# A change to a kernel

A Trainium2 kernel in raw Bass. Each change is traced through the code before it is run; then its result is given, and at the end why.

## The inputs

From the reference program:

~~~python
kernel_name = 'mk_flamingo_gated_d2_seqx_r2_4098f0'
~~~

The reference program's inputs, by name, type and shape:

~~~text
x: float32 [8, 100, 512]
ctx_1024: float32 [8, 722, 512]
mask_Bx1xSxS2_ik0: int32 [8, 1, 100, 722]
g_xattn: float32 [2]
g_ffn: float32 [2]
L0_xattn_w_q: float32 [512, 512]
L0_xattn_b_q: float32 [512]
L0_xattn_w_k: float32 [512, 512]
L0_xattn_b_k: float32 [512]
L0_xattn_w_v: float32 [512, 512]
L0_xattn_b_v: float32 [512]
L0_xattn_w_out: float32 [512, 512]
L0_xattn_b_out: float32 [512]
L0_ffn_gate_w: float32 [512, 64]
L0_ffn_shared_gate_w: float32 [512, 1]
L0_ffn_shared_gate_up_w: float32 [512, 2048]
L0_ffn_shared_down_w: float32 [1024, 512]
L0_ffn_expert_gate_up_w: float32 [64, 512, 512]
L0_ffn_expert_down_w: float32 [64, 256, 512]
L1_xattn_Wq: float32 [512, 512]
L1_xattn_bq: float32 [512]
L1_xattn_Wk: float32 [512, 512]
L1_xattn_bk: float32 [512]
L1_xattn_Wv: float32 [512, 512]
L1_xattn_bv: float32 [512]
L1_xattn_Wo: float32 [512, 512]
L1_xattn_bo: float32 [512]
L1_ffn_gate_w: float32 [512, 8]
L1_ffn_gate_b: float32 [8]
L1_ffn_sh_w1: float32 [512, 2048]
L1_ffn_sh_b1: float32 [2048]
L1_ffn_sh_w2: float32 [2048, 512]
L1_ffn_sh_b2: float32 [512]
L1_ffn_ew1: float32 [8, 512, 2048]
L1_ffn_eb1: float32 [8, 2048]
L1_ffn_ew2: float32 [8, 2048, 512]
L1_ffn_eb2: float32 [8, 512]
~~~

## The kernel

This version passes the check below. Parts that the changes do not touch are left out, as marked.

~~~python
import numpy as np
import concourse.bass as bass
from concourse import mybir
from contextlib import ExitStack
F32 = mybir.dt.float32
F32R = mybir.dt.float32r
I32 = mybir.dt.int32
U32 = mybir.dt.uint32
ALU = mybir.AluOpType
ACT = mybir.ActivationFunctionType
AX = mybir.AxisListType
P = 128
B, S, D = 8, 100, 512
SK = 722
H, DH = 16, 32
DC = D // P
HPC = P // DH
T = B * S
# ... lines 19 to 26 left out
E0, K0, CAP, I0, IS0 = 64, 8, 256, 256, 1024
E1, K1, I1 = 8, 2, 2048
TILES0 = (T * K0 + E0 * P) // P
# ... lines 30 to 36 left out
RING = 6
# ... lines 38 to 41 left out
PARTS = ((0, 0), (0, 1), (1, 0))
# ... lines 43 to 63 left out
def layer_norm(nc, env, loads, inputs=None):
    with ExitStack() as cx:
        def sb(n, s):
            return cx.enter_context(nc.sbuf_tensor(env.name(n), s, F32))
        def sem(n):
            return env.semaphore(n)
# ... lines 70 to 81 left out
        with nc.Block() as block:
# ... lines 83 to 107 left out
            def _(act):
# ... lines 109 to 113 left out
                for t in range(B):
                    act.wait_ge(turned, t + 1)
                    act.activation(xnT[:, :, t * S:(t + 1) * S], pT[t % 2][:, :, :], ACT.Copy).then_inc(copied, 1)
# ... lines 117 to 128 left out
            def _(sp):
                if inputs:
                    x_rows, g_attention, g_ffn = inputs
                    sp.dma_start(env.gate[:, 0:2], g_attention.broadcast_to([P, 2])).then_inc(gate_in, 16)
                    sp.dma_start(env.gate[:, 2:4], g_ffn.broadcast_to([P, 2])).then_inc(gate_in, 16)
# ... lines 134 to 137 left out
def attention(nc, env, layer, masked, w_q, b_q, w_k, b_k, w_v, b_v, w_o, b_o):
    with ExitStack() as cx:
        def sb(n, s, dt=F32):
            return cx.enter_context(nc.sbuf_tensor(env.name(n), s, dt))
        def sem(n):
            return env.semaphore(n)
# ... lines 144 to 150 left out
        NS = len(SPLIT)
        high_ready, low_ready = sem("high_ready"), sem("low_ready")
        with ExitStack() as cq:
# ... lines 154 to 172 left out
            with nc.Block() as block:
                @block.sync
                def _(sp):
                    if ahead:
                        sp.dma_start(bq[:, :], b_q).then_inc(wq_in, 16)
                    sp.dma_start(bo[:, :], b_o.broadcast_to([S, D])).then_inc(bo_in, 16)
# ... lines 179 to 210 left out
                def _(dve):
                    dve.wait_ge(wq_in, 16 if ahead else 32)
                    for n in range(2 * DC):
# ... lines 214 to 221 left out
                        if not ahead and 4 <= n < 4 + NS:
                            k0, k1 = SPLIT[n - 4]
                            dve.wait_ge(high_ready, n - 3)
                            dve.tensor_tensor(ctx[1][:, :, k0:k1], first_raw[:, :, k0:k1],
                                              ctx[0][:, :, k0:k1].bitcast(F32), ALU.subtract).then_inc(low_ready, 1)
                if not ahead:
                    @block.scalar
                    def _(act):
                        for n, (raw_w, w) in enumerate(((wk_raw, wk), (wv_raw, wv))):
                            act.wait_ge(kv_in[n], 16)
                            act.activation(w[0][:, :, :], raw_w[:, :, :], ACT.Copy).then_inc(high_done, 1)
# ... lines 233 to 240 left out
        qb = [[sb(f"qb{p}{part}", [P, DC, S], F32R) for part in ("_high", "_low")] for p in range(2)]
# ... lines 242 to 357 left out
        def split_high(act, part):
            k0, k1 = SPLIT[part]
            act.activation(ctx[0][:, :, k0:k1], raw[:, :, k0:k1], ACT.Copy).then_inc(high_ready, 1)
        def split_low(dve, b, part):
            k0, k1 = SPLIT[part]
            dve.wait_ge(high_ready, b * NS + part + 1)
            dve.tensor_tensor(ctx[1][:, :, k0:k1], raw[:, :, k0:k1], ctx[0][:, :, k0:k1].bitcast(F32), ALU.subtract)\
                .then_inc(low_ready, 1)
# ... lines 366 to 368 left out
        with nc.Block() as block:
            @block.sync
            def _(sp):
                if masked:
                    sp.dma_start(madd[0][:, :].bitcast(I32), env.mask[0]).then_inc(mask_in[0], 16)
                sp.dma_start(raw, env.ctxT[1]).then_inc(ctx_in, 16)
                if masked:
                    sp.dma_start(madd[1][:, :].bitcast(I32), env.mask[1]).then_inc(mask_in[1], 16)
# ... lines 377 to 389 left out
                for t in range(B):
                    sp.wait_ge(xn_done, t + 1)
                    sp.dma_start(env.xn_rows[t * S:(t + 1) * S, :], xn[:, t, :]).then_inc(env.rows_out, 16)
            @block.gpsimd
            def _(pool):
# ... lines 395 to 397 left out
                def prepare(b, p, turn):
# ... lines 399 to 411 left out
                    pool.tensor_tensor(low, src, high.bitcast(F32), ALU.subtract).then_inc(q_ready, 1)
# ... lines 413 to 543 left out
            def _(dve):
# ... lines 545 to 562 left out
                def segments_apart(b, g):
# ... lines 564 to 567 left out
                    dve.tensor_tensor(apart[:, g, :, :], least[:, g, :].unsqueeze(1).broadcast_to([S, 2, HPC]),
                                      less_max[:, g, :, :], ALU.subtract).then_inc(apart_done, 1)
# ... lines 570 to 589 left out
                def layer_norm_of(t0, t1):
                    part = 1 if t0 else 0
# ... lines 592 to 597 left out
                    dve.wait_ge(var_done, t1 + part)
                    dve.tensor_scalar(stats[:, t0:t1, 0], mv[:, t0:t1, 1], EPS, None, ALU.add).then_inc(var_done, 1)
                    dve.wait_ge(std_done, part + 1)
                    dve.reciprocal(rstd[:, t0:t1], std[:, t0:t1]).then_inc(rstd_done, 1)
                    dve.wait_ge(rstd_done, part + 1)
                    for t in range(t0, t1):
                        dve.tensor_scalar(xn[:, t, :], x[:, t, :], mv[:, t, 0:1], rstd[:, t:t + 1],
                                          ALU.subtract, ALU.mult).then_inc(xn_done, 1)
# ... lines 606 to 699 left out
            def _(act):
                def turned(b, g, j):
                    act.wait_ge(pv_mm, b * NG + g + 1)
                    for half in range(2):
                        act.wait_ge(t_mm, 2 * (b * H + g * HPC + j) + half + 1)
                        act.activation(pTs[:, g % 2, j, 3 * half:3 * half + 3, :].rearrange("k c q -> k (c q)"),
                                       pt[:, half, 0:3 * S], ACT.Copy).then_inc(t_out, 1)
# ... lines 707 to 722 left out
                def next_high(b, part):
                    act.wait_ge(ctx_in, b * 16)
                    act.wait_ge(piece_mm, b * NPIECE + (PIECES.index(LAST_READER[part]) + 1 - NPIECE))
# ... lines 726 to 793 left out
                def roots(t0, t1, part):
                    act.wait_ge(var_done, t1 + part + 1)
                    act.activation(std[:, t0:t1], stats[:, t0:t1, 0], ACT.Sqrt).then_inc(std_done, 1)
                roots(0, B - 1, 0)
                for t in range(B):
# ... lines 799 to 801 left out
                    act.activation(xnT[:, :, t * S:(t + 1) * S],
                                   ps[t % HPC][:, 0:DC * S].rearrange("p (c q) -> p c q", c=DC), ACT.Copy).then_inc(xn_copied, 1)
def dense_and_route(nc, env, layer, E, K, gate_b, b_up, w_down, b_down):
    swiglu = layer == 0
# ... lines 806 to 808 left out
    with ExitStack() as cx:
        def sb(n, s, dt=F32):
            return cx.enter_context(nc.sbuf_tensor(env.name(n), s, dt))
        def sem(n):
            return env.semaphore(n)
        def pb(n, s):
            return cx.enter_context(nc.psum_tensor(env.name(n), s, F32))
        xnT, acc, wg, wu = env.xnT, env.acc_tiles, env.wg, env.wu
        UPW = 2 * IS0 if swiglu else I1
        def before_it(*shapes, dt=F32R):
            with ExitStack() as later:
                return [later.enter_context(nc.sbuf_tensor(env.name("after"), s, dt)) for s in shapes]
# ... lines 821 to 839 left out
        ones, before = sb("ones", [P, P]), sb("before", [P, P])
# ... lines 841 to 843 left out
        NS = slots // P
# ... lines 845 to 862 left out
                second, *env.xg_first = [later.enter_context(nc.sbuf_tensor(env.name("after"), s, dt)) for s, dt in (
                    ([P, K, 3, NS], F32R), ([P, D], F32), ([P, D], F32))]
# ... lines 865 to 872 left out
        if not swiglu:
            table = unused[0:NS, :, :]
        slot_at = sb("slot_at", [P, G, K], I32 if swiglu else U32)
        gate_in, up_in, small_in = env.gate_in, env.up_in, sem("small_in")
        NM = 2 if swiglu else 1
# ... lines 878 to 880 left out
        xs, ws = env.xs, [env.ws[0:2], [env.ws[2], sb("ws1_low", [P, DC, NM, P], F32R)]]
        x_high, x_low, w_high, w_low = sem("x_high"), sem("x_low"), sem("w_high"), sem("w_low")
# ... lines 883 to 887 left out
        NT = TILES0 if swiglu else TILES1 + AHEAD1
# ... lines 889 to 899 left out
        texp, tcount = sb("texp", [1, NT]), sb("tcount", [1, 1])
# ... lines 901 to 918 left out
        env.x_in = [sem(f"x_in{p}") for p in range(2 if swiglu else 1)]
        shapes_ready, rows_back, env.sum_begun = sem("shapes_ready"), sem("rows_back"), sem("sum_begun")
# ... lines 921 to 930 left out
        with nc.Block() as block:
            @block.sync
            def _(sp):
                if not swiglu:
                    sp.dma_start(b1[:, :], b_up).then_inc(small_in, 16)
                    sp.dma_start(gb[:, :], gate_b.broadcast_to([P, E])).then_inc(small_in, 16)
                    sp.dma_start(rowb[:, :], b_down.broadcast_to([P, D])).then_inc(small_in, 16)
# ... lines 938 to 944 left out
                if not swiglu:
                    sp.wait_ge(env.rows_out, 16 * B)
# ... lines 947 to 950 left out
                if NDH > 1:
                    sp.wait_ge(w_low, FC)
# ... lines 953 to 970 left out
                if swiglu:
                    sp.wait_ge(up_mm, NP_)
                    for n in range(RING):
                        sp.dma_start(env.ring[:, n, :, :], env.w_expert[n]).then_inc(env.ring_in[n], 16)
                for t in range(G):
                    begin_sum(t)
                sp.wait_ge(env.rows_out, 16 * B)
            @block.gpsimd
            def _(pool):
# ... lines 980 to 1012 left out
                pool.iota(tile_i[:, :], pattern=[[1, NT]], base=0, channel_multiplier=0).then_inc(const_done, 1)
                def split_low(f):
                    pool.wait_ge(w_high, f + 1)
                    pool.sem_inc(passed, 1)
                    pool.tensor_tensor(ws[f % 2][1][:, :, :, :], wu_by_chunk[:, :, :, f * P:(f + 1) * P],
                                       ws[f % 2][0][:, :, :, :].bitcast(F32), ALU.subtract).then_inc(w_low, 1)
                    pool.wait_ge(w_low, f + 1)
                    pool.sem_inc(passed, 1)
# ... lines 1021 to 1054 left out
                if swiglu:
# ... lines 1056 to 1063 left out
                    pool.wait_ge(env.rows_out, 16 * B)
# ... lines 1065 to 1079 left out
                if not swiglu:
                    pool.wait_ge(env.rows_out, 16 * B)
# ... lines 1082 to 1086 left out
            def _(pe):
# ... lines 1088 to 1098 left out
                for n in range(NP_):
# ... lines 1100 to 1117 left out
                    if f < LOWS_BY_POOL:
                        pe.wait_ge(w_low, f + 1)
# ... lines 1120 to 1168 left out
            def _(act):
                act.wait_ge(up_in, 16)
                def split_high(f):
                    if f >= 2:
                        act.wait_ge(up_mm, 2 * f - 2)
                    act.activation(ws[f % 2][0][:, :, :, :], wu_by_chunk[:, :, :, f * P:(f + 1) * P], ACT.Copy)\
                        .then_inc(w_high, 1)
                split_high(0)
                for half in range(2):
                    at = slice(half * TH, (half + 1) * TH)
                    act.activation(xs[0][:, :, at], xnT[:, :, at], ACT.Copy).then_inc(x_high, 1)
                    act.wait_ge(logit_rows, half + 1)
                    act.activation(logitT[:, at], pg[half][0:EX, 0:TH], ACT.Copy).then_inc(logit_rows_out, 1)
# ... lines 1182 to 1186 left out
                def high_of_hidden(n):
                    f, at = n // 2, slice(n % 2 * TH, (n % 2 + 1) * TH)
                    act.wait_ge(up_out, n + 1)
                    act.activation(hidden_high(f)[:, at], hT[:, f, at], ACT.Copy).then_inc(down_high, 1)
# ... lines 1191 to 1196 left out
                for n in range(NP_):
                    f, half = n // 2, n % 2
                    act.wait_ge(up_mm, n + 1)
                    if swiglu:
# ... lines 1201 to 1205 left out
                        act.activation(up[n % 2][:, :], pu[n % 2][:, 0:TH], ACT.Copy).then_inc(up_out, 1)
                    else:
# ... lines 1208 to 1214 left out
                        if n == NP_ - 4:
                            act.wait_ge(w_low, FC)
# ... lines 1217 to 1229 left out
                if swiglu:
                    act.wait_ge(sig_ready, 1)
                    act.wait_ge(env.rows_out, 16 * B)
# ... lines 1233 to 1245 left out
            def _(dve):
                steps = [0]
                def link(ins):
                    steps[0] += 1
                    ins.then_inc(route_step, 1)
                    dve.wait_ge(route_step, steps[0])
                def over_experts(a):
                    return a.unsqueeze(2).broadcast_to([P, G, E])
                for half in range(2):
                    at = slice(half * TH, (half + 1) * TH)
                    dve.wait_ge(x_high, half + 1)
# ... lines 1257 to 1289 left out
                part, n, at = eq[:, :, :, :].rearrange("s t k e -> s t (k e)"), K, 0
                while n > 1:
# ... lines 1292 to 1295 left out
                    part, at = half_sum, at + G * n * E
# ... lines 1297 to 1333 left out
                if swiglu:
# ... lines 1335 to 1341 left out
                    dve.tensor_tensor(weight_low[:, :, :], weight[:, :, :], weight_high[:, :, :].bitcast(F32),
                                      ALU.subtract).then_inc(slots_ready, 1)
# ... lines 1344 to 1347 left out
                if swiglu:
                    for n in range(BY_POOL, NP_):
                        f, half = n // 2, n % 2
                        if half == 0 and f + 1 < FC:
                            late = f + 1
                            dve.wait_ge(w_high, late + 1)
# ... lines 1354 to 1360 left out
                else:
# ... lines 1362 to 1365 left out
                    def low_of_hidden(n, count):
                        f, at = n // 2, slice(n % 2 * TH, (n % 2 + 1) * TH)
                        dve.wait_ge(down_high, count)
                        dve.tensor_tensor(hidden_low[:, f, at], hT[:, f, at], hidden_high(f)[:, at].bitcast(F32), ALU.subtract)\
                            .then_inc(down_low, 1)
                    def low_of_weights(hf, m, count):
                        dve.wait_ge(down_high, count)
                        for f in (2 * m, 2 * m + 1):
                            last = dve.tensor_tensor(down_low_of[hf][:, f, :], wd[hf][:, f, :],
                                                     down_high_of(hf, f).bitcast(F32), ALU.subtract)
# ... lines 1376 to 1381 left out
                def look_up(r):
                    link(dve.tensor_tensor(by_tile[:, :, :],
                                           tile_n[:, r:r + NR].unsqueeze(2).broadcast_to([1, NR, E]),
                                           ends[0:1, :].unsqueeze(1).broadcast_to([1, NR, E]), ALU.is_ge))
                    link(dve.tensor_reduce(texp[:, r:r + NR], by_tile[:, :, :], AX.X, ALU.add))
                def tile_tables():
# ... lines 1388 to 1393 stand in the diff
                        link(dve.tensor_tensor(by_turn, texp[:, :].unsqueeze(2).broadcast_to([1, NT, turns]),
                                               ring_n[:, :].unsqueeze(1).broadcast_to([1, NT, turns]), ALU.is_ge))
                        link(dve.tensor_reduce(turn_of[:, :], by_turn, AX.X, ALU.add))
# ... lines 1397 to 1402 stand in the diff
                    link(dve.tensor_reduce(tcount[:, :], texp[:, 0:NT // step], AX.X, ALU.add))
                    link(dve.tensor_copy(env.tile_count[:, 0:1], tcount[:, :]))
                    link(dve.tensor_scalar(tcount[:, :], tcount[:, :], -1.0, None, ALU.add))
                    link(dve.tensor_copy(env.tile_count[:, 1:2], tcount[:, :]))
                    link(dve.tensor_copy(env.tile_ends[:, 0:E], ends[0:1, :]))
                def slot_ones(t):
                    if t >= 2:
                        dve.wait_ge(slot_mm, t - 1)
                    dve.tensor_tensor(at_row[t % 2][:, :, :], row_n[:, :].unsqueeze(1).broadcast_to([P, K, P]),
                                      slot_row[:, t, :].unsqueeze(2).broadcast_to([P, K, P]), ALU.is_equal)\
                        .then_inc(row_done, 1)
                    dve.tensor_tensor(at_tile[t % 2][:, :, 1, :], column_n[:, :].unsqueeze(1).broadcast_to([P, K, NS]),
                                      slot_tile[:, t, :].unsqueeze(2).broadcast_to([P, K, NS]), ALU.is_equal)\
# ... lines 1416 to 1423 left out
                for n in range(NDH * G):
# ... lines 1425 to 1448 left out
                    if n < NT // NR:
# ... lines 1450 to 1452 left out
                    if n == NT // NR:
# ... lines 1454 to 1463 left out
def experts_swiglu(nc, env, w_expert):
    with ExitStack() as cx:
        def sb(n, s, dt=F32):
            return cx.enter_context(nc.sbuf_tensor(env.name(n), s, dt))
        def sem(n):
            return env.semaphore(n)
        def pb(n, s):
            return cx.enter_context(nc.psum_tensor(env.name(n), s, F32))
        ident = env.ident
        FI = I0 // P
        ring = env.ring
# ... lines 1475 to 1485 stand in the diff
        ring_in, w_ready = env.ring_in, sem("w_ready")
        x_in = env.x_in
        added, sum_at_ready = [sem(f"added{p}") for p in range(2)], sem("sum_at_ready")
        index_ready, passed = sem("index_ready"), sem("passed")
        x_mm, x_ready, gu_mm, silu_done, h_ready = sem("x_mm"), sem("x_ready"), sem("gu_mm"), sem("silu_done"), sem("h_ready")
        h_mm, hT_ready, d_mm, y_ready = sem("h_mm"), sem("hT_ready"), sem("d_mm"), sem("y_ready")
        x_clear = sem("x_clear")
        raw_in, rest_in = [sem(f"raw_in{n}") for n in range(3)], sem("rest_in")
        ctx_high, w_high, ahead_low = sem("ctx_high"), sem("w_high"), sem("ahead_low")
        env.early_banks = [pb(f"pk{n}", [P, 512]) for n in range(EARLY)]
        def last_pair_of(engine):
# ... lines 1497 to 1502 stand in the diff
                def load(e, n):
                    sp.dma_start(ring[:, n, :, :], w_expert[bass.ds(e, 1), :, :, :].rearrange("a p c n -> (a p) c n"))\
                        .then_inc(ring_in[n], 16)
                def arrived(n, turn):
                    sp.wait_ge(ring_in[n], turn * 16 + 16)
                    sp.sem_inc(w_ready, 1)
                def replace(turn, n):
                    ahead = n + 2
                    arrived(ahead % RING, turn - 1 + ahead // RING)
                    e = turn * RING + (n - RING)
                    at = slice(e, e + 1) if isinstance(e, int) else bass.ds(e, 1)
                    ended = sp.value_load(env.tile_ends[0:1, at], min_val=1, max_val=TILES0)
                    sp.wait_ge(d_mm, ended)
                    load(turn * RING + n, n)
                for n in range(2):
                    arrived(n, 0)
                turns, rest = E0 // RING, E0 % RING
                with sp.Fori(1, turns) as turn:
                    for n in range(RING):
                        replace(turn, n)
                for n in range(rest):
                    replace(turns, n)
                for e in range(E0 - RING + 2, E0):
                    arrived(e % RING, e // RING)
# ... lines 1527 to 1532 stand in the diff
            @block.gpsimd
            def _(pool):
                n_pairs = pairs_of(pool)
                for p in range(2):
                    pool.memset(xg[p][:, :], 0.0).then_inc(x_clear, 1)
                pool.wait_ge(x_clear, 2)
                def fetch(t, p):
                    at = slice(t, t + 1) if isinstance(t, int) else bass.ds(t, 1)
# ... lines 1541 to 1543 left out
                    pool.indirect_dma_start(
                        out=xg[p][:, :], out_offset=None, in_=env.xn_rows[:, :],
                        in_offset=bass.IndirectOffsetOnAxis(ap=index_now[p][:, 0:1], axis=0),
                        bounds_check=T - 1, oob_is_err=False).then_inc(x_in[p], 16)
                def fetch_next(i, p):
                    pool.wait_ge(x_mm, i * 2 + (p - 1))
# ... lines 1550 to 1554 left out
                def add_rows(i, p, first=False):
                    t = i * 2 + p
                    at = slice(t, t + 1) if isinstance(t, int) else bass.ds(t, 1)
# ... lines 1558 to 1565 left out
                    pool.indirect_dma_start(
                        out=env.moe_sum[p][:, :], in_=y[p][:, :], in_offset=None, compute_op=ALU.add,
                        out_offset=bass.IndirectOffsetOnAxis(ap=sum_at[p][:, 0:1], axis=0),
# ... lines 1569 to 1588 left out
                    pool.wait_ge(x_in[p], n_pairs * 16 + 16)
                    pool.sem_inc(passed, 1)
            @block.tensor
            def _(pe):
                n_pairs = pairs_of(pe)
                def rows_turned(p, arrived, rows=xg):
                    pe.wait_ge(x_in[p], arrived)
# ... lines 1596 to 1616 stand in the diff
                    for f in range(FI):
# ... lines 1618 to 1624 stand in the diff
                        last = pe.matmul(pd[p][:, :], hT[p][:, f, :], wdn[f], start=f == 0, stop=f == FI - 1)
                    last.then_inc(d_mm, 1)
                def tile(t, i, p, first):
                    gate_up(t, p, lambda: None if first else hidden_turned(t - 1, 1 - p))
                    rows_turned(1 - p, (i + p) * 16 + 16, env.xg_first if first else xg)
                    if not first:
# ... lines 1631 to 1643 left out
            def _(act):
                n_pairs = pairs_of(act)
                act.sem_inc(y_ready, 2)
                def row_out(t, i, p, first=False):
                    act.wait_ge(d_mm, t + 1)
                    if not first:
                        act.wait_ge(added[p], i * 16)
                    at = slice(t, t + 1) if isinstance(t, int) else bass.ds(t, 1)
                    act.activation(y[p][:, :], pd[p][:, :], ACT.Copy, scale=env.slot_weight[:, at]).then_inc(y_ready, 1)
# ... lines 1653 to 1669 stand in the diff
                    act.activation(env.mid_first[0][:, :, k0:k1], env.raw_ahead[2][:, :, k0:k1], ACT.Copy)\
# ... lines 1671 to 1685 stand in the diff
                def hidden_out(t, p):
                    dve.wait_ge(h_mm, t + 1)
                    dve.tensor_copy(hT[p][:, :, :], ph[:, 0:FI, :]).then_inc(hT_ready, 1)
# ... lines 1689 to 1697 stand in the diff
                    tile(i * 2, 0, False)
                    tile(i * 2 + 1, 1, False)
                hidden_out(n_pairs * 2 - 1, 1)
                for n, (k0, k1) in enumerate(SPLIT):
                    dve.wait_ge(ctx_high, n + 1)
                    dve.tensor_tensor(env.mid_first[1][:, :, k0:k1], env.raw_ahead[2][:, :, k0:k1],
                                      env.mid_first[0][:, :, k0:k1].bitcast(F32), ALU.subtract).then_inc(ahead_low, 1)
                for n in range(2):
                    dve.wait_ge(w_high, n + 1)
                    dve.tensor_tensor(env.wide_first[2 * n + 1][:, :, :], env.raw_ahead[n][:, :, :],
                                      env.wide_first[2 * n][:, :, :].bitcast(F32), ALU.subtract).then_inc(ahead_low, 1)
def experts_gelu(nc, env, w_chunks, b_up, b_down):
    with ExitStack() as cx:
        def sb(n, s, dt=F32):
            return cx.enter_context(nc.sbuf_tensor(env.name(n), s, dt))
        def sem(n):
            return env.semaphore(n)
        def pb(n, s):
            return cx.enter_context(nc.psum_tensor(env.name(n), s, F32))
        ident = env.ident
        NQ = I1 // 512
# ... lines 1719 to 1724 left out
        xT = [sb(f"xT{part}", [P, DC, P], F32R) for part in ("_high", "_low")]
        WS, WS_DOWN = (0, 1, 2, 1), {1: 0, 2: 2}
        ws = [[sb(f"ws{n}{part}", [P, 4, 512], F32R) for part in ("_high", "_low")] for n in range(3)]
        x_high = sem("x_high")
        w_high, w_low = [sem(f"w_high{q}") for q in range(NQ)], [sem(f"w_low{q}") for q in range(NQ)]
# ... lines 1730 to 1732 left out
        hs = [sb(f"hs{part}", [P, 2, FQ, P], F32R) for part in ("_high", "_low")]
# ... lines 1734 to 1736 left out
        px = pb("px", [P, DC, P])
# ... lines 1738 to 1744 left out
        x_mm, x_ready, biased, h_ready = sem("x_mm"), sem("x_ready"), sem("biased"), sem("h_ready")
# ... lines 1746 to 1754 left out
        with nc.Block() as block:
# ... lines 1756 to 1778 left out
            def _(pool):
                n_tiles = tiles_of(pool)
                def fetch(t):
# ... lines 1782 to 1785 left out
                    pool.indirect_dma_start(
                        out=xg[:, :], out_offset=None, in_=env.xn_rows[:, :],
                        in_offset=bass.IndirectOffsetOnAxis(ap=index_now[:, 0:1], axis=0)).then_inc(x_in, 16)
# ... lines 1789 to 1802 left out
                def fetch_next(t):
                    pool.wait_ge(x_mm, t)
# ... lines 1805 to 1819 left out
            def _(pe):
                n_tiles = tiles_of(pe)
                pe.sem_inc(down_mm, NQ)
                def rows_turned(t):
# ... lines 1824 to 1826 left out
                    last.then_inc(x_mm, 1)
                rows_turned(0)
                with pe.Fori(0, n_tiles) as t:
                    e = expert_of(pe, t)
                    def up(q):
                        pe.wait_ge(w_low[q], t + 2)
# ... lines 1833 to 1863 left out
                    pe.wait_ge(x_ready, t + 1)
# ... lines 1865 to 1878 left out
            def _(act):
                n_tiles = tiles_of(act)
                def split_high(t, q, e):
                    act.wait_ge(w_in[q], e * 16 + 16)
                    act.activation(ws[WS[q]][0][:, :, :], w[q][:, :, :], ACT.Copy).then_inc(w_high[q], 1)
                def split_down_high(t, q, e):
                    act.wait_ge(w_in[NQ + q], e * 16 + 16)
                    act.activation(ws[WS_DOWN[q]][0][:, :, :], w[NQ + q][:, :, :], ACT.Copy).then_inc(d_high[q], 1)
                def x_high_out(t):
                    act.wait_ge(x_mm, t + 1)
                    act.activation(xT[0][:, :, :], px[:, :, :], ACT.Copy).then_inc(x_high, 1)
# ... lines 1890 to 1893 left out
                with act.Fori(0, n_tiles) as t:
# ... lines 1895 to 1904 left out
                    def hidden_out(q):
                        act.wait_ge(h_mm, t * NQ + q + 1)
                        dst, ready = (hs[0], hs_high) if q in WS_DOWN else (hT, hT_ready)
                        act.activation(dst[:, q // 2], ph[q % 2][:, :, :], ACT.Copy).then_inc(ready, 1)
# ... lines 1909 to 1930 left out
            def _(dve):
# ... lines 1932 to 1934 left out
                for q in range(NQ):
                    dve.sem_inc(w_low[q], 1)
                for q in WS_DOWN:
                    dve.sem_inc(d_low[q], 1)
                def split_low(t, q):
                    dve.wait_ge(w_high[q], t + 1)
                    dve.tensor_tensor(ws[WS[q]][1][:, :, :], w[q][:, :, :], ws[WS[q]][0][:, :, :].bitcast(F32),
                                      ALU.subtract).then_inc(w_low[q], 1)
                def split_down_low(t, q):
                    parts = ws[WS_DOWN[q]]
                    dve.wait_ge(d_high[q], t + 1)
                    dve.tensor_tensor(parts[1][:, :, :], w[NQ + q][:, :, :], parts[0][:, :, :].bitcast(F32),
                                      ALU.subtract).then_inc(d_low[q], 1)
                def x_low_out(t):
                    dve.wait_ge(x_high, t + 1)
                    dve.tensor_tensor(xT[1][:, :, :], px[:, :, :], xT[0][:, :, :].bitcast(F32), ALU.subtract)\
                        .then_inc(x_ready, 1)
# ... lines 1952 to 1991 left out
def combine_and_normalise(nc, env):
    with ExitStack() as cx:
        def sb(n, s, dt=F32):
            return cx.enter_context(nc.sbuf_tensor(env.name(n), s, dt))
        def sem(n):
            return env.semaphore(n)
# ... lines 1998 to 2016 left out
        with nc.Block() as block:
            @block.sync
            def _(sp):
                for t in range(B):
                    for part, sums in zip(moe, env.moe_sum):
                        sp.dma_start(part[:, t, :], sums[t * S:(t + 1) * S, :]).then_inc(sums_in[t], 16)
# ... lines 2023 to 2037 left out
            def _(act):
# ... lines 2039 to 2041 left out
                for i, what in enumerate(MADE_AHEAD):
# ... lines 2043 to 2050 left out
                    else:
                        act.activation(v0[:, what[1], :], bank_of(what)[:, :], ACT.Copy).then_inc(v_out, 1)
                for t in range(B):
                    act.wait_ge(turned, t + 1)
                    act.activation(xnT[:, :, t * S:(t + 1) * S], pT[t % 2][:, :, :], ACT.Copy).then_inc(copied, 1)
            @block.vector
            def _(dve):
                def keys_low(n):
                    g, (k0, k1) = K_AHEAD[n][1], SEG[K_AHEAD[n][2]]
                    dve.wait_ge(k_high, n + 1)
                    dve.scalar_tensor_tensor(out=kT[1][:, g, k0:k1], in0=bank_of(K_AHEAD[n])[:, 0:k1 - k0],
                                             scalar=bk[:, g:g + 1], in1=kT[0][:, g, k0:k1].bitcast(F32),
                                             op0=ALU.add, op1=ALU.subtract).then_inc(k_out, 1)
# ... lines 2064 to 2077 left out
                for t in range(B):
                    dve.tensor_scalar(xn[:, t, :], x[:, t, :], mv[:, t, 0:1], rstd[:, t:t + 1],
                                      ALU.subtract, ALU.mult).then_inc(xn_done, 1)
                keys_low(6)
                keys_low(7)
def program(nc, a, out):
    env = Env()
# ... lines 2085 to 2088 left out
    env.name = name
    held = []
    def semaphore(n):
        held.append(nc.alloc_semaphore(name(n)))
        return held[-1]
    env.semaphore = semaphore
# ... lines 2095 to 2098 left out
    env.ctxT, env.mask = a["ctxT"], a["mask"]
    env.xn_rows = nc.dram_tensor("xn_rows", [TOKEN_ROWS, D], F32).ap()
    env.moe_sums = [nc.dram_tensor(f"moe_sum{n}", [MOE_ROWS, D], F32).ap() for n in range(2)]
    env.x_rows = nc.dram_tensor("x_rows", [T, D], F32).ap()
    slot_table = nc.dram_tensor("slot_table", [SLOTS1 + G * P * K1, 2], F32).ap()
    with ExitStack() as cx:
        def sb(n, s, dt=F32):
            return cx.enter_context(nc.sbuf_tensor(n, s, dt))
        with nc.sbuf_tensor("hidden_high", [P, 8, T], F32R) as hidden_high, nc.sbuf_tensor("last_high", [P, 1, D], F32R) as last_high:
            env.hidden_high, env.last_high = hidden_high, last_high
        with nc.sbuf_tensor("x_tiles", [P, G, D], F32) as x_tiles:
            env.x_tiles = x_tiles
        env.x = sb("x", [S, B, D])
        with nc.sbuf_tensor("after_xnT", [P, K0, 3, SLOTS0 // P], F32R) as after_xnT:
            env.after_xnT = [after_xnT]
        env.xnT, env.ident = sb("xnT", [P, DC, T]), sb("ident", [P, P])
        env.gate = sb("gate", [P, 4])
        env.inputs = (a["x"], a["g_xattn"], a["g_ffn"])
        def first(side, *shapes):
            with ExitStack() as cx:
                return [cx.enter_context(nc.sbuf_tensor(name("first"), s, dt, side=side)) for s, dt in shapes]
        env.mid_first = first("left", *[([P, DC, SK], F32R)] * 2)
        weights = [([P, DC, D], F32R)] * 4
        attends = first("right", *weights, ([P, DC, D], F32), ([P, DC, T], F32), ([P, KC, D], F32),
                        ([P, DC, S], F32), *[([S, SK], F32)] * 2)
        env.wide_first, env.wide_later = attends[0:4], attends[4:]
        kept = first("left", ([P, 2 * DC * SK], F32), *[([P, DC], F32)] * 3, ([P, KC, D], F32),
                     ([P, 2, HPC, KC, S], F32), *[([P, DC, SK], F32R)] * 2, *[([P, DC, D], F32)] * 2, ([P, DC, SK], F32))
        env.kT, env.raw_ahead = kept[6:8], kept[8:11]
        env.wq_ahead, env.bk_ahead = first("left", ([P, 2 * DC * SK + 5232], F32), ([P, DC, D], F32), ([P, DC], F32))[1:]
        env.kv_ahead = [a[f"l1_{n}"] for n in ("wk", "wv", "bk", "wq")]
        def attend(layer):
            pre = f"l{layer}_"
            attention(nc, env, layer, layer == 0, *(a[pre + n] for n in ("wq", "bq", "wk", "bk", "wv", "bv", "wo", "bo")))
# ... lines 2133 to 2141 stand in the diff
            env.slot_token, env.slot_weight = table("slot_token", [P, SLOTS0 // P], U32), table("slot_weight", [P, SLOTS0 // P])
        def layer_of(layer, dense_args, experts):
            EX = E0 + 1 if layer == 0 else E1
            NM = 2 if layer == 0 else 1
            env.wu, *rest = first("right", ([P, DC, 2048], F32), *[([P, DC, T], F32R)] * 2, *[([P, DC, NM, P], F32R)] * 3,
                                 ([P, G, EX - 1 if layer == 0 else EX], F32R))
            env.xs, env.ws, env.chosen_r = rest[0:2], rest[2:5], rest[5]
# ... lines 2149 to 2151 left out
            with nc.sbuf_tensor(f"mid{layer}", [P, 2 * DC * SK], F32) as mid, ExitStack() as held_here:
                env.mid = mid
                env.xn, env.acc_tiles = (mid[rows, 0:n * D].rearrange("s (t n) -> s t n", n=D)
                                         for rows, n in ((slice(0, S), B), (slice(0, P), G)))
# ... lines 2156 to 2165 left out
                env.gate_in, env.up_in, env.rows_out = semaphore("gate_in"), semaphore("up_in"), semaphore("rows_out")
                pre = f"l{layer}_"
                env.gate_w, env.w_up = a[pre + "gate"], a[pre + "up"]
                with ExitStack() as until_experts:
                    right = held_here if layer == 0 else until_experts
                    env.ring = right.enter_context(nc.sbuf_tensor(f"ring{layer}", [P, RING, DC + I0 // P, D], F32, side="right"))
                    if layer == 0:
                        env.ring_in = [semaphore(f"ring_in{n}") for n in range(RING)]
# ... lines 2174 to 2180 left out
        env.moe_sum, env.w_expert = env.moe_sums[0:2], a["l0_ew"]
        layer_of(0, (E0, K0, None, None, a["l0_down"], None), lambda: experts_swiglu(nc, env, a["l0_ew"]))
        env.slot_table, env.moe_sum = slot_table, [out.rearrange("b s n -> (b s) n")]
        layer_of(1, (E1, K1, a["l1_gate_b"], a["l1_up_b"], a["l1_down"], a["l1_down_b"]),
                 lambda: experts_gelu(nc, env, a["l1_ew"], a["l1_eb1"], a["l1_eb2"]))
def lay_out(i):
# ... lines 2187 to 2193 left out
    def row(b):
# ... lines 2195 to 2228 left out
~~~

## The check

Each version is built for the chip and then run in the instruction-level simulator with its race detector on. The run must end, and the outputs must be finite and agree with the reference within bounds. A version can fail by a data race, a semaphore race, a deadlock, NaN or inf, wrong values, a read of memory that it has not written, or a refusal by the build. The simulator fills memory that was never written with NaN and refuses most reads of bytes that still belong to an earlier tile.

## Change 1, to the kernel above

~~~diff
--- before.py
+++ after.py
@@ -1388,6 +1388,8 @@
                     link(dve.tensor_scalar(texp[:, :], texp[:, :], float(E - 1), None, ALU.min))
                     link(dve.tensor_copy(env.tile_expert[:, 0:NT], texp[:, :]))
                     if swiglu:
+                        link(dve.tensor_copy(env.tile_expert[:, NT:NT + 2], texp[:, NT - 1:NT].broadcast_to([1, 2])))
+                    if swiglu:
                         turns = E // RING
                         by_turn = by_tile[:, :, :].rearrange("a r e -> a (r e)")[:, 0:NT * turns]                            .rearrange("a (t n) -> a t n", n=turns)
                         link(dve.tensor_copy(ring_n[:, :], ring_i[:, :]))
@@ -1397,6 +1399,7 @@
                         link(dve.scalar_tensor_tensor(out=texp[:, :], in0=turn_of[:, :], scalar=-float(RING),
                                                       in1=texp[:, :], op0=ALU.mult, op1=ALU.add))
                         link(dve.tensor_copy(env.tile_buffer[:, 0:NT], texp[:, :]))
+                        link(dve.tensor_copy(env.tile_buffer[:, NT:NT + 2], texp[:, NT - 1:NT].broadcast_to([1, 2])))
                     step = 2 if swiglu else 1
                     evens = tile_n[:, :].rearrange("a (n s) -> a n s", s=step)[:, :, 0]
                     link(dve.tensor_scalar(texp[:, 0:NT // step], evens, ends[0:1, E - 1:E], None, ALU.is_lt))
@@ -1475,11 +1478,13 @@
         index_now = [sb(f"index_now{p}", [P, 1], U32) for p in range(2)]
         sum_at = [sb(f"sum_at{p}", [P, 1], U32) for p in range(2)]
         xg = [sb(f"xg{p}", [P, D]) for p in range(2)]
-        xT = [sb(f"xT{p}", [P, DC, P]) for p in range(2)]
+        xT = [sb(f"xT{part}", [P, DC, P], F32R) for part in ("_high", "_low")]
         sg = [sb(f"sg{p}", [P, I0]) for p in range(2)]
         h = [sb(f"h{p}", [P, I0]) for p in range(2)]
         hT = [sb(f"hT{p}", [P, FI, P]) for p in range(2)]
         y = [sb(f"y{p}", [P, D]) for p in range(2)]
+        ws = [[sb(f"ws{p}{part}", [P, DC, 2 * I0], F32R) for part in ("_high", "_low")] for p in range(2)]
+        x_high, gu_high, gu_low, parts_done = sem("x_high"), sem("gu_high"), sem("gu_low"), sem("parts_done")
         px, ph = pb("px", [P, DC, P]), pb("ph", [P, 4, P])
         pgu = [pb(f"pgu{p}", [P, 2 * I0]) for p in range(2)]
         pd = [pb(f"pd{p}", [P, D]) for p in range(2)]
@@ -1497,6 +1502,10 @@
             return engine.value_load(env.tile_count[0:1, 1:2], min_val=MIN_PAIRS0 - 1, max_val=TILES0 // 2 - 1)
         def pairs_of(engine):
             return engine.value_load(env.tile_count[0:1, 0:1], min_val=MIN_PAIRS0, max_val=TILES0 // 2)
+        def gate_up_weights(engine, t):
+            at = slice(t, t + 1) if isinstance(t, int) else bass.ds(t, 1)
+            place = engine.value_load(env.tile_buffer[0:1, at], min_val=0, max_val=RING - 1)
+            return ring[:, bass.ds(place, 1), 0:DC, :].rearrange("p a c n -> p (a c) n")
         with nc.Block() as block:
             @block.sync
             def _(sp):
@@ -1527,6 +1536,7 @@
                 for n, (there, src) in enumerate(((env.raw_ahead[2], env.ctxT[0]), (env.raw_ahead[0], env.kv_ahead[0]),
                                                   (env.raw_ahead[1], env.kv_ahead[1]))):
                     sp.dma_start(there[:, :, :], src).then_inc(raw_in[n], 16)
+                sp.wait_ge(parts_done, 1)
                 sp.dma_start(env.bk_ahead[:, :], env.kv_ahead[2]).then_inc(rest_in, 16)
                 sp.dma_start(env.wq_ahead[:, :, :], env.kv_ahead[3]).then_inc(rest_in, 16)
                 sp.wait_ge(rest_in, 32)
@@ -1596,21 +1606,20 @@
                     for c in range(DC):
                         last = pe.transpose(px[:, c, :], rows[p][:, c * P:(c + 1) * P], ident[:, :])
                     last.then_inc(x_mm, 1)
-                def weights(t, row):
+                def down_weights(t):
                     at = slice(t, t + 1) if isinstance(t, int) else bass.ds(t, 1)
                     place = pe.value_load(env.tile_buffer[0:1, at], min_val=0, max_val=RING - 1)
-                    return [ring[:, bass.ds(place, 1), row + n, :].rearrange("p a n -> p (a n)")
-                            for n in range(DC if row == 0 else FI)]
+                    return [ring[:, bass.ds(place, 1), DC + n, :].rearrange("p a n -> p (a n)") for n in range(FI)]
                 def gate_up(t, p, between):
-                    at = slice(t, t + 1) if isinstance(t, int) else bass.ds(t, 1)
-                    e = pe.value_load(env.tile_expert[0:1, at], min_val=0, max_val=E0 - 1)
-                    wgu = weights(t, 0)
-                    pe.wait_ge(w_ready, e + 1)
+                    pe.wait_ge(gu_low, t + 1)
                     pe.wait_ge(x_ready, t + 1)
                     for c in range(DC):
                         if c == DC // 2:
                             between()
-                        last = pe.matmul(pgu[p][:, :], xT[p][:, c, :], wgu[c], start=c == 0, stop=c == DC - 1)
+                        for i, j in PARTS:
+                            last = pe.matmul(pgu[p][:, :], xT[i][:, c, :], ws[p][j][:, c, :],
+                                             start=c == 0 and (i, j) == PARTS[0],
+                                             stop=c == DC - 1 and (i, j) == PARTS[-1])
                     last.then_inc(gu_mm, 1)
                 def hidden_turned(t, p):
                     pe.wait_ge(h_ready, t + 1)
@@ -1618,7 +1627,7 @@
                         last = pe.transpose(ph[:, f, :], h[p][:, f * P:(f + 1) * P], ident[:, :])
                     last.then_inc(h_mm, 1)
                 def down(t, p):
-                    wdn = weights(t, DC)
+                    wdn = down_weights(t)
                     pe.wait_ge(y_ready, t + 1)
                     pe.wait_ge(hT_ready, t + 1)
                     for f in range(FI):
@@ -1653,17 +1662,33 @@
                 def silu(t, p):
                     act.wait_ge(gu_mm, t + 1)
                     act.activation(sg[p][:, :], pgu[p][:, 0:I0], ACT.Silu).then_inc(silu_done, 1)
-                silu(0, 0)
-                silu(1, 1)
+                def x_high_out(t):
+                    act.wait_ge(x_mm, t + 1)
+                    act.activation(xT[0][:, :, :], px[:, :, :], ACT.Copy).then_inc(x_high, 1)
+                def split_high(t, p):
+                    at = slice(t, t + 1) if isinstance(t, int) else bass.ds(t, 1)
+                    e = act.value_load(env.tile_expert[0:1, at], min_val=0, max_val=E0 - 1)
+                    wgu = gate_up_weights(act, t)
+                    act.wait_ge(w_ready, e + 1)
+                    act.activation(ws[p][0][:, :, :], wgu, ACT.Copy).then_inc(gu_high, 1)
+                def units(t, p):
+                    silu(t, p)
+                    x_high_out(t + 1)
+                    split_high(t + 2, p)
+                x_high_out(0)
+                split_high(0, 0)
+                split_high(1, 1)
+                units(0, 0)
+                units(1, 1)
                 row_out(0, 0, 0, True)
-                silu(2, 0)
+                units(2, 0)
                 row_out(1, 0, 1, True)
-                silu(3, 1)
+                units(3, 1)
                 row_out(2, 1, 0)
                 with act.Fori(2, n_pairs) as i:
-                    silu(i * 2, 0)
+                    units(i * 2, 0)
                     row_out(i * 2 - 1, i - 1, 1)
-                    silu(i * 2 + 1, 1)
+                    units(i * 2 + 1, 1)
                     row_out(i * 2, i, 0)
                 act.wait_ge(raw_in[0], 16)
                 for k0, k1 in SPLIT:
@@ -1671,15 +1696,23 @@
                         .then_inc(ctx_high, 1)
                 last_pair = last_pair_of(act)
                 row_out(last_pair * 2 + 1, last_pair, 1)
+                act.wait_ge(gu_low, last_pair * 2 + 3)
+                act.sem_inc(parts_done, 1)
                 for n in range(2):
                     act.wait_ge(raw_in[n + 1], 16)
                     act.activation(env.wide_first[2 * n][:, :, :], env.raw_ahead[n][:, :, :], ACT.Copy).then_inc(w_high, 1)
             @block.vector
             def _(dve):
                 n_pairs = pairs_of(dve)
-                def rows_out(t, p):
-                    dve.wait_ge(x_mm, t + 1)
-                    dve.tensor_copy(xT[p][:, :, :], px[:, :, :]).then_inc(x_ready, 1)
+                def rows_out(t):
+                    dve.wait_ge(x_high, t + 1)
+                    dve.tensor_tensor(xT[1][:, :, :], px[:, :, :], xT[0][:, :, :].bitcast(F32), ALU.subtract)\
+                        .then_inc(x_ready, 1)
+                def split_low(t, p):
+                    wgu = gate_up_weights(dve, t)
+                    dve.wait_ge(gu_high, t + 1)
+                    dve.tensor_tensor(ws[p][1][:, :, :], wgu, ws[p][0][:, :, :].bitcast(F32), ALU.subtract)\
+                        .then_inc(gu_low, 1)
                 def hidden(t, p):
                     dve.wait_ge(silu_done, t + 1)
                     dve.tensor_tensor(h[p][:, :], sg[p][:, :], pgu[p][:, I0:], ALU.mult).then_inc(h_ready, 1)
@@ -1689,9 +1722,11 @@
                 def tile(t, p, first):
                     if not first:
                         hidden_out(t - 1, 1 - p)
-                    rows_out(t + 1, 1 - p)
+                    split_low(t + 1, 1 - p)
+                    rows_out(t + 1)
                     hidden(t, p)
-                rows_out(0, 0)
+                rows_out(0)
+                split_low(0, 0)
                 tile(0, 0, True)
                 tile(1, 1, False)
                 with dve.Fori(1, n_pairs) as i:
@@ -2133,9 +2168,9 @@
         def routing_tables(layer, held_here):
             def table(n, s, dt=F32):
                 return held_here.enter_context(nc.sbuf_tensor(f"{n}{layer}", s, dt))
-            env.tile_expert, env.tile_count = table("tile_expert", [1, TILES0], I32), table("tile_count", [1, 2], I32)
+            env.tile_expert, env.tile_count = table("tile_expert", [1, TILES0 + 2], I32), table("tile_count", [1, 2], I32)
             env.tile_ends = table("tile_ends", [1, E0], I32)
-            env.tile_buffer = table("tile_buffer", [1, TILES0], I32)
+            env.tile_buffer = table("tile_buffer", [1, TILES0 + 2], I32)
             env.index_first = [table(f"index_first{p}_", [P, 1], U32) for p in range(2 if layer == 0 else 1)]
             if layer == 1:
                 env.xg_first = [table("xg_first", [P, D])]
~~~

### Trace

1. The hunks in order.
- Routing tables: two extra entries (NT, NT+1) are filled in `tile_expert` and `tile_buffer`, through `link`.
- `xT`: one buffer per tile parity becomes one high/low F32R pair. `ws` adds four [P, 4, 512] F32R tensors. New semaphores are `x_high, gu_high, gu_low, parts_done`.
- `gate_up_weights`: a ring view at a loaded place, used by ACT and DVE.
- SP: the `bk_ahead` and `wq_ahead` loads now wait for `parts_done`.
- PE: `gate_up` waits on `gu_low` and `x_ready` and runs 12 matmuls; its `w_ready` wait is gone. `down_weights` keeps rows DC..DC+1.
- ACT: `units` = silu(t), x_high_out(t+1), split_high(t+2); a `parts_done` signal is added at the tail.
- DVE: `rows_out` becomes a subtraction; `split_low` is new.
- Both tables grow to TILES0+2.

2. Table bounds. TILES0 = (6400+8192)/128 = 114. With 57 pairs the last t is 113, so split_high reads index 115 of 116 entries. Entries 114 and 115 come from `texp[:, NT - 1:NT].broadcast_to([1, 2])`. The expert copy runs before `texp` is rewritten and the buffer copy after it. With expert 63 clamped, the buffer is 63-60 = 3. Both values lie inside the loads' ranges. `link` waits after each write.

3. Operand legality. `ring[:, ds, 0:DC, :]` is [P,1,4,512] and becomes [P,4,512], matching `ws`. ACT writes F32R by Copy. DVE subtracts two SBUF tensors that both start at partition 0. In `rows_out` only `px` is in PSUM, so there is one PSUM input. Both matmul operands are F32R, and 512 fp32 outputs fill one bank. `start` is set only on c=0, PARTS[0]. The transposes in `between()` go to `ph`, another bank, so they clear no bits of `pgu`.

4. Is the single `xT` overwritten too early? x_high_out(t+1) follows silu(t), which waits `gu_mm` >= t+1, so gate_up(t) has finished reading. DVE's low write of t+1 waits `x_high` >= t+2, which comes later still. DVE's read of xT[0] for t ended before `x_ready` t+1, which gate_up(t) needed.

5. `px`: ACT reads it first and DVE after `x_high`, so the two do not collide on the bank. PE's rows_turned(t+1) comes after gate_up(t), whose `x_ready` t+1 wait covers both readers of t.

6. `ws[p]`: split_high(t+2) follows `gu_mm` t+1, hence after gate_up(t). gate_up(t) had waited `gu_low` t+1, so DVE's reads are over too. split_low(t+1) waits `gu_high` t+2, issued in units(t-1) after `gu_mm` t, so the old low half is free.

7. The `w_ready` wait removed from PE: ACT waits `w_ready` e+1 in split_high, DVE follows through `gu_high`, and PE through `gu_low`. `down` for the same tile sits behind that chain. SP replaces a slot only after `d_mm` reaches the expert's end, which follows both split reads of its tiles.

8. First trips. ACT: x_high_out(0) needs x_mm 1, then splits 0 and 1 need at most w_ready 2, which SP gives with no d_mm wait. units(0): gu_mm 1, x_mm 2, split 2 with w_ready at most 3 (`arrived(2, 0)` precedes the first d_mm wait). DVE: rows_out(0), split_low(0), split_low(1), rows_out(1), hidden(0). PE tile 1: gu_low 2, x_ready 2 and h_ready 1 are all met; rows_turned(2), then down(0) with y_ready initially 2. units(1) then splits tile 3, expert at most 3, needing w_ready 4, which follows d_mm >= ends[0] = 1, given by down(0).

9. Middle trip: does looking ahead two tiles close a cycle with the ring? w_ready for expert E follows d_mm >= ends[E-3]. Tile t+2 of expert E has ends[E-3] <= t when experts E-2 and E-1 each have a tile. At units(t), down(t-1) can run: it needs y_ready t, so row_out(t-3), already issued, and hT_ready t from DVE's tile(t) head. That gives d_mm = t, exactly enough. Experts E-2 and E-1 both without a tile would break it. The load of `ended` has min_val=1 and the average is 100 rows per expert, so this is unlikely, though the printed lines do not exclude it.

10. Pool: ACT now waits x_mm t+2 before row_out(t-1). PE already issued rows_turned(t+1) before down(t-1), and row_out(t-1) always needed that down, so no new dependency on fetches arises.

11. Tail. DVE makes split_low 0..2n, so gu_low ends at 2n+1; ACT waits last_pair*2+3 = 2n+1, which is reachable. ACT's last x_high_out(2n) needs x_mm 2n+1, and PE turns one tile ahead. split_high for 2n and 2n+1 uses expert 63, needing ends[57], long passed.

12. Left-side space, in floats after `mid`. Tables with small tensors padded to 32 bytes give about 568; index tensors 32; xg, xT, sg, h, hT, y 4608; about 5208 in all. `wq_ahead` starts at 5232 and spans 2048, `bk_ahead` after it, so both fall in ws[0][0] and the head of ws[0][1]. Their last writes and reads are split 2n, covered by gu_low 2n+1. The unfinished split_high(2n+1) touches ws[1][0], about 9300..11350, outside them. That is what `parts_done` needs. ws ends near 5776+13400 = 19176 from the base, below `raw_ahead[0]` at 5776+24+3072+4800+5776 = 19448. kT overlaps ws but is written only after this block.

13. Right side: `wide_first` covers part of ring slot 3, where expert 63 lies. ACT's writes follow the gu_low wait; DVE's write of wide_first[3] waits w_high 2, an increment by an ACT instruction later than split_high(2n+1). The Trainium skill's PSUM page calls ScalarE's queue strict FIFO, so that read is over.

14. `env.xg_first` is placed in the dense phase through a temporary stack and read by PE for tiles 0 and 1, while ACT may already write ws[0][0] and ws[1][0]. Tile 1's rows have no order against split_high(1,1). Whether the bytes overlap depends on left-out lines before the `second` allocation, so this stays open.

15. Other PSUM: pgu[p] is reused after hidden(t) via h_ready in gate_up(t+1); ph and pd waits are unchanged.

16. Weighing: no certain fault is met. The open risks are the `xg_first` placement (a race) and experts without a tile (a hang). The riskiest proven access is the load of `wq_ahead` over ws[0], closed by `act.wait_ge(gu_low, last_pair * 2 + 3)`. The forecast is a pass.

Verdict before the run: it passes the check (chance of passing: 72 in 100).

### Result

The version passed the check. It also gave the right result on a Trainium2 chip.

## Why change 1 passed

A near version failed with a data race:

~~~text
RaceCondition: Single-core race (core 0)
READ(first_21) without proper synchronization with prior op WRITE(first_21) that updates raw_in1_325 to 16, but this READ only waited on raw_in1_325 >= 0. The prior op is SDMA packets on HWDGE queue of SP (qSPDynamicHW) engines 0,1,2,3,4,5,6,7,8,9,10,11,12,13,14,15 (#126 on engine 0).
Prior Instruction I-9682 :  SP DMACopy out=[dt.float32@first_21_set:[[2048, 128], [1, 2048]]] in=[dt.float32@in_l1_wk_set:[[2048, 128], [1, 2048]]] queue=qSPDynamicHW mode=Copy oob_is_err=True cce_op=AluOpType.bypass single_packet=False ant_dge_precooked=True  update:S[raw_in1_325]+=16
[cut]
~~~

From that version to this one:

~~~diff
--- before.py
+++ after.py
@@ -1485,5 +1485,5 @@
         y = [sb(f"y{p}", [P, D]) for p in range(2)]
         ws = [[sb(f"ws{p}{part}", [P, DC, 2 * I0], F32R) for part in ("_high", "_low")] for p in range(2)]
-        x_high, w_high, w_low, parts_done = sem("x_high"), sem("w_high"), sem("w_low"), sem("parts_done")
+        x_high, gu_high, gu_low, parts_done = sem("x_high"), sem("gu_high"), sem("gu_low"), sem("parts_done")
         px, ph = pb("px", [P, DC, P]), pb("ph", [P, 4, P])
         pgu = [pb(f"pgu{p}", [P, 2 * I0]) for p in range(2)]
@@ -1612,5 +1612,5 @@
                     return [ring[:, bass.ds(place, 1), DC + n, :].rearrange("p a n -> p (a n)") for n in range(FI)]
                 def gate_up(t, p, between):
-                    pe.wait_ge(w_low, t + 1)
+                    pe.wait_ge(gu_low, t + 1)
                     pe.wait_ge(x_ready, t + 1)
                     for c in range(DC):
@@ -1671,5 +1671,5 @@
                     wgu = gate_up_weights(act, t)
                     act.wait_ge(w_ready, e + 1)
-                    act.activation(ws[p][0][:, :, :], wgu, ACT.Copy).then_inc(w_high, 1)
+                    act.activation(ws[p][0][:, :, :], wgu, ACT.Copy).then_inc(gu_high, 1)
                 def units(t, p):
                     silu(t, p)
@@ -1697,5 +1697,5 @@
                 last_pair = last_pair_of(act)
                 row_out(last_pair * 2 + 1, last_pair, 1)
-                act.wait_ge(w_low, last_pair * 2 + 3)
+                act.wait_ge(gu_low, last_pair * 2 + 3)
                 act.sem_inc(parts_done, 1)
                 for n in range(2):
@@ -1711,7 +1711,7 @@
                 def split_low(t, p):
                     wgu = gate_up_weights(dve, t)
-                    dve.wait_ge(w_high, t + 1)
+                    dve.wait_ge(gu_high, t + 1)
                     dve.tensor_tensor(ws[p][1][:, :, :], wgu, ws[p][0][:, :, :].bitcast(F32), ALU.subtract)\
-                        .then_inc(w_low, 1)
+                        .then_inc(gu_low, 1)
                 def hidden(t, p):
                     dve.wait_ge(silu_done, t + 1)
~~~

The easiest place to break was the name of the new semaphore. `experts_swiglu` already binds `ctx_high, w_high, ahead_low = sem("ctx_high"), sem("w_high"), sem("ahead_low")`, printed after the `ws` line. In the near version that line rebinds `w_high`, so the closures of `split_high`, `split_low` and the tail share one semaphore. The per-tile increments then meet the tail's `dve.wait_ge(w_high, n + 1)` long before ACT has run `act.wait_ge(raw_in[n + 1], 16)` and its copy. DVE is free to read `env.raw_ahead[0]` while it is still loading.

The message fits. The write brings in `l1_wk`, which is `env.kv_ahead[0]`, and updates `raw_in1`. The read of `first_21` "only waited on raw_in1_325 >= 0". The reading instruction is cut off; it is likely DVE's subtraction for n = 0.

With `gu_high`, only the two tail copies increment `w_high`, each after its load's 16. A wait for n + 1 therefore carries the load's completion to DVE. That is the rule in the code: a count proves the load only if it cannot be reached without an increment that comes after the load. The DMA page adds that landed data is shown by the full 16. The look-ahead overlay also holds, through `act.wait_ge(gu_low, last_pair * 2 + 3)` before `parts_done`.

The trace in hindsight. Steps 4 to 7 close the new buffers and step 12 the overlay; recounted, `gu_low` ends at 2n+1 and `last_pair * 2 + 3` is also 2n+1. Step 13 touches the deciding place, "waits w_high 2, an increment by an ACT instruction later than split_high(2n+1)". That holds because `gu_high` is a separate name, but the trace never asked whether the new names collide with old ones, nor who orders DVE's read of `raw_ahead`. Step 14 rested on left-out lines; the simulator's pass closes the `xg_first` race for that build. Step 9's hang did not occur on the inputs run; other routings are not run.

To carry over. When a change adds semaphores to a long function, check each new name against later bindings in the same scope, and check that a tail wait's count cannot be reached without an increment that comes after the load that the wait is meant to prove.
